# Finer first output pieces, a later row-scale turn, and a reordered expert-pick tail in the raw-semaphore metaformer kernel

A Trainium2 kernel in raw Bass, reviewed for correctness before it was run.

## The reference

~~~python
import numpy as np
import jax
import jax.numpy as jnp
def _softmax(x, axis=-1):
    return jax.nn.softmax(x, axis=axis)
def _gelu(x):
    return jax.nn.gelu(x, approximate=True)
def _silu(x):
    return jax.nn.silu(x)
def _sigmoid(x):
    return jax.nn.sigmoid(x)
def _layernorm(x, axis=-1, eps=1e-05):
    m = jnp.mean(x, axis=axis, keepdims=True)
    v = jnp.var(x, axis=axis, keepdims=True)
    return (x - m) / jnp.sqrt(v + eps)
def _scatter_add(tgt, idx, src, axis=0):
    return tgt.at[idx].add(src)
def _segment_sum(src, seg, n):
    return jax.ops.segment_sum(src, seg, n)
kernel_name = 'mk_metaformer_d1_conv_nchw128_r2_7d71d3'
def setup_inputs(seed: int=0):
    np.random.seed(seed)
    _w = jnp.asarray
    def _rec_inputs():
        import jax
        import jax.numpy as jnp
        _gk = jax.random.key(seed)
        x = 7.22e-05 + 1 * jax.random.normal(jax.random.fold_in(_gk, 1), (16, 64, 32, 32), jnp.float32)
        return x
    x = _rec_inputs()
    def _L0_conv_setup():
        import jax, jax.numpy as jnp
        import numpy as np
        from jax import lax
        def _conv2d_nchw(x, w, pad_h):
            return lax.conv_general_dilated(x, w, window_strides=(1, 1), padding=((pad_h, pad_h), (0, 0)), dimension_numbers=('NCHW', 'OIHW', 'NCHW'))
        key = jax.random.key(seed)
        ks = jax.random.split(key, 7)
        B, C, S, W = (16, 64, 32, 32)
        NH = 64
        return {'image': jax.random.normal(ks[0], (B, C, S, W), dtype=jnp.float32), 'w_itos': jax.random.normal(ks[1], (4 * NH, C, 3, 1), dtype=jnp.float32) * 0.05, 'b_itos': jax.random.normal(ks[2], (4 * NH,), dtype=jnp.float32) * 0.05, 'w_stos': jax.random.normal(ks[3], (4 * NH, NH, 3, 1), dtype=jnp.float32) * 0.05, 'b_stos': jax.random.normal(ks[4], (4 * NH,), dtype=jnp.float32) * 0.05, 'h0': jax.random.normal(ks[5], (NH, W, 1), dtype=jnp.float32), 'c0': jax.random.normal(ks[6], (NH, W, 1), dtype=jnp.float32)}
    _L0_conv_all = _L0_conv_setup()
    _L0_conv_in = {k: v for k, v in _L0_conv_all.items() if k in ('w_itos', 'b_itos', 'w_stos', 'b_stos', 'h0', 'c0')}
    del _L0_conv_all
    def _L0_ffn_setup():
        import jax, jax.numpy as jnp
        import numpy as np
        B, S, D, E, H, O, K = (256, 1024, 64, 32, 256, 64, 8)
        key = jax.random.key(seed)
        k0, k1, k2, k3 = jax.random.split(key, 4)
        x = jax.random.normal(k0, (B, S, D), dtype=jnp.float32)
        gate_w = jax.random.normal(k1, (E, D), dtype=jnp.float32) * (1.0 / np.sqrt(D))
        gate_b = jnp.zeros((E,), dtype=jnp.float32)
        weight1 = jax.random.uniform(k2, (E, D + 1, H), dtype=jnp.float32, minval=-1.0, maxval=1.0) * (1.0 / np.sqrt(D + 1))
        weight2 = jax.random.uniform(k3, (E, H + 1, O), dtype=jnp.float32, minval=-1.0, maxval=1.0) * (1.0 / np.sqrt(H + 1))
        return {'x': x, 'gate_w': gate_w, 'gate_b': gate_b, 'weight1': weight1, 'weight2': weight2}
    _L0_ffn_all = _L0_ffn_setup()
    _L0_ffn_in = {k: v for k, v in _L0_ffn_all.items() if k in ('gate_w', 'gate_b', 'weight1', 'weight2')}
    del _L0_ffn_all
    return {'x': x, 'L0_conv_w_itos': _L0_conv_in['w_itos'], 'L0_conv_b_itos': _L0_conv_in['b_itos'], 'L0_conv_w_stos': _L0_conv_in['w_stos'], 'L0_conv_b_stos': _L0_conv_in['b_stos'], 'L0_conv_h0': _L0_conv_in['h0'], 'L0_conv_c0': _L0_conv_in['c0'], 'L0_ffn_gate_w': _L0_ffn_in['gate_w'], 'L0_ffn_gate_b': _L0_ffn_in['gate_b'], 'L0_ffn_weight1': _L0_ffn_in['weight1'], 'L0_ffn_weight2': _L0_ffn_in['weight2']}
def reference(x, L0_conv_w_itos, L0_conv_b_itos, L0_conv_w_stos, L0_conv_b_stos, L0_conv_h0, L0_conv_c0, L0_ffn_gate_w, L0_ffn_gate_b, L0_ffn_weight1, L0_ffn_weight2):
    import jax
    import jax.numpy as jnp
    def _L0_conv_ref(image, w_itos, b_itos, w_stos, b_stos, h0, c0):
        import jax, jax.numpy as jnp
        import numpy as np
        from jax import lax
        def _conv2d_nchw(x, w, pad_h):
            return lax.conv_general_dilated(x, w, window_strides=(1, 1), padding=((pad_h, pad_h), (0, 0)), dimension_numbers=('NCHW', 'OIHW', 'NCHW'))
        B = image.shape[0]
        mask = jnp.ones_like(w_itos).at[:, :, 2:, :].set(0.0)
        fs = _conv2d_nchw(image, w_itos * mask, pad_h=1) + b_itos[None, :, None, None]
        fs_t = jnp.moveaxis(fs, 2, 0)
        h = jnp.broadcast_to(h0[None], (B,) + h0.shape)
        c = jnp.broadcast_to(c0[None], (B,) + c0.shape)
        def step(carry, f_j):
            h, c = carry
            pre = _conv2d_nchw(h, w_stos, pad_h=1) + b_stos[None, :, None, None] + f_j[..., None]
            i, g, f, o = jnp.split(pre, 4, axis=1)
            c_new = jax.nn.sigmoid(f) * c + jax.nn.sigmoid(i) * jnp.tanh(g)
            h_new = c * jax.nn.sigmoid(o)
            return ((h_new, c_new), h_new)
        _, hs = lax.scan(step, (h, c), fs_t)
        return jnp.moveaxis(hs[..., 0], 0, 2)
    def _L0_ffn_ref(x, gate_w, gate_b, weight1, weight2):
        import jax, jax.numpy as jnp
        import numpy as np
        B, S, D, E, H, O, K = (256, 1024, 64, 32, 256, 64, 8)
        Bn, Sn, Dn = x.shape
        logits = jnp.einsum('bsd,ed->bse', x, gate_w) + gate_b
        probs = jax.nn.softmax(logits, axis=1)
        vals, idx = jax.lax.top_k(probs.transpose(0, 2, 1), K)
        topv = vals.transpose(0, 2, 1)
        topi = idx.transpose(0, 2, 1)
        flat_idx = topi.reshape(Bn, K * E)
        gathered = jnp.take_along_axis(x, flat_idx[:, :, None], axis=1)
        gathered = gathered.reshape(Bn, K, E, Dn)
        pooled = jnp.einsum('bked,bke->bed', gathered, topv)
        ones = jnp.ones((E, Bn, 1), dtype=x.dtype)
        h = jnp.concatenate([pooled.transpose(1, 0, 2), ones], axis=-1)
        h = jax.nn.gelu(jnp.einsum('ebd,edh->ebh', h, weight1), approximate=False)
        h = jnp.concatenate([h, ones], axis=-1)
        out = jnp.einsum('ebh,eho->ebo', h, weight2)
        out = out.transpose(1, 0, 2)
        weighted = jnp.einsum('beo,bke->bkeo', out, topv).reshape(Bn, K * E, O)
        outputs = jnp.zeros((Bn, Sn, O), dtype=x.dtype)
        outputs = outputs.at[jnp.arange(Bn)[:, None], flat_idx].add(weighted)
        return outputs
    def _gn(v, G=32, eps=1e-05):
        B_, C_, H_, W_ = v.shape
        g = v.reshape(B_, G, C_ // G, H_, W_)
        m = jnp.mean(g, axis=(2, 3, 4), keepdims=True)
        s = jnp.var(g, axis=(2, 3, 4), keepdims=True)
        return ((g - m) / jnp.sqrt(s + eps)).reshape(v.shape)
    def _ln_c(v, eps=1e-06):
        m = jnp.mean(v, axis=1, keepdims=True)
        s = jnp.var(v, axis=1, keepdims=True)
        return (v - m) / jnp.sqrt(s + eps)
    def _ln_t(v, eps=1e-05):
        m = jnp.mean(v, axis=-1, keepdims=True)
        s = jnp.var(v, axis=-1, keepdims=True)
        return (v - m) / jnp.sqrt(s + eps)
    def _to_tokens(v):
        B_, C_, H_, W_ = v.shape
        return v.reshape(B_, C_, H_ * W_).transpose(0, 2, 1)
    def _from_tokens(t, like):
        B_, C_, H_, W_ = like.shape
        return t.transpose(0, 2, 1).reshape(B_, C_, H_, W_)
    x = x + _L0_conv_ref(_ln_c(x), L0_conv_w_itos, L0_conv_b_itos, L0_conv_w_stos, L0_conv_b_stos, L0_conv_h0, L0_conv_c0)
    t = _to_tokens(x)
    t = t + _L0_ffn_ref(_ln_t(t), L0_ffn_gate_w, L0_ffn_gate_b, L0_ffn_weight1, L0_ffn_weight2)
    x = _from_tokens(t, x)
    return x
_drawn_inputs = setup_inputs
def setup_inputs(seed=0):
    import zlib
    import numpy as np
    out = dict(_drawn_inputs(seed))
    spreads = {'L0_ffn_gate_b': (0.0, 0.1)}
    factors = {'L0_conv_b_stos': 3.137,
     'L0_ffn_gate_w': 8.0,
     'L0_ffn_weight1': 8.0,
     'L0_ffn_weight2': 8.0}
    for name, (base, spread) in spreads.items():
        noise = np.random.default_rng([zlib.crc32(name.encode()), seed]).standard_normal(out[name].shape)
        drawn = base * np.exp(spread * noise) if base else spread * noise
        out[name] = jnp.asarray(drawn.astype(out[name].dtype))
    for name, factor in factors.items():
        out[name] = (out[name] * factor).astype(out[name].dtype)
    return out
~~~

## The kernel before

This version passed the check below.

Parts that the change does not touch are left out, as marked.

~~~python
from contextlib import ExitStack
import concourse.bass as bass
from concourse import mybir
F32 = mybir.dt.float32
F16 = mybir.dt.float16
ACT = mybir.ActivationFunctionType
ALU = mybir.AluOpType
AX = mybir.AxisListType
B, C, S, W = 16, 64, 32, 32
E, K, H = 32, 8, 256
NB = B // 2
HALF_E = E // 2
COLS = NB * W
RT = 4
TOK = RT * W
NT = S // RT
NG = NB // 2
QUAD = 4
GATES = 4 * C
LAST = S - 1
GATE_ORDER = (3, 2, 0, 1)
O, F, I, G = range(4)
SWAPPED = (I, G)
PAD = W + 2
W_TAPS = ((1, 0), (1, 1), (1, 2), (0, 0), (0, 1))
N_TAPS = len(W_TAPS)
H_TAPS, X_TAPS = range(3), range(3, 5)
ROW_ABOVE, ROW_HERE = 3, 4
EPS_CONV, EPS_FFN = 1e-6, 1e-5
EARLY = 5
BEST_EARLY = ((6, 2), (6, 3), (7, 2))
YS = 4
DMA = 16
BN = 6
MARK = 3.0e38
X_LOADS = ((0, 1), (1, 2), (2, 4), (4, 8))
AHEAD = 3
def half(h):
    return slice(C * h, C * h + C)
def image(g, q):
    return 2 * (QUAD * (g // 2) + q) + g % 2
def wait(eng, sem, value):
    if value > 0:
        eng.wait_ge(sem, value)
def metaformer(nc, x, w_itos, b_itos, w_stos, b_stos, h0, c0, gate_w, gate_b, w1, w2, out, scratch0, scratch1):
    ctx = ExitStack()
    with ctx:
        def sb(name, shape, dt=F32):
            return ctx.enter_context(nc.sbuf_tensor(name, shape, dt))
        def sem(name):
            return ctx.enter_context(nc.semaphore(name))
# ... lines 52 to 118 left out
        psum = [ctx.enter_context(nc.psum_tensor(f"ps{i}", [128, 512], F32)) for i in range(6)]
        ps_end = ctx.enter_context(nc.psum_tensor("ps_end", [128, 2, 512], F32))
# ... lines 121 to 124 left out
        W_BANKS, W_READY = (0, 0, 1, 2, 2), (2, 2, 3, 5, 5)
        PICK_BANKS = psum[4:6] + psum[0:2]
        RB_BANKS = psum[1], psum[3], psum[2], psum[0]
        POOL_BANKS = psum[6], psum[7], psum[2], psum[3]
        IDLE_BANK = psum[7]
        PT_BANK = psum[6]
        HID_BANKS = psum[0:2] + psum[4:6]
        HT_BANKS = psum[2:4] + psum[6:8]
        O_BANKS, OT_BANKS, OB_BANK = psum[0:2], psum[4:6], psum[0]
        Y_BANKS = psum[6:8] + psum[2:4] + [psum[1]] + psum[4:6] + [psum[0]]
# ... lines 135 to 236 left out
        def _(q):
            def load_x(u, halves):
                for h in halves:
                    q.dma_start(xc[half(h), :, u, :], x_cm[h, :, :, u * TOK:u * TOK + TOK]).then_inc(s_x[u], DMA)
            def load_later(n):
                if n < 4:
# ... lines 243 to 252 left out
            def spread_r0(u):
                q.wait_ge(s_r0_kept, u)
                q.dma_start(scratch0[u % 2], r0t[:, u % 2, :]).then_inc(s_r0_stored, DMA)
                q.wait_ge(s_r0_stored, DMA * u)
                wait(q, s_xr, 2 * (u - 1))
                for h in range(2):
                    q.dma_start(rb[half(h), :, :], scratch0[u % 2].rearrange("(b h) t -> h b t", h=2)[h]
                                .partition_broadcast(C)).then_inc(s_rb_in, DMA)
            def spread_r1(u):
                q.wait_ge(s_r1_kept, u + 1)
                wait(q, s_rbf_in, QUAD * DMA * u)
                q.dma_start(scratch1[:, :], r1t[:, :]).then_inc(s_r1_stored, DMA)
                q.wait_ge(s_r1_stored, DMA * (u + 1))
                wait(q, s_scaled_logits, u)
                r_g = scratch1.rearrange("(m q a) t -> q m a t", m=2, a=2)
                for k in range(QUAD):
                    q.dma_start(rbf[E * k:E * k + E, :, :].rearrange("p (m a) t -> p m a t", a=2),
                                r_g[k].partition_broadcast(E)).then_inc(s_rbf_in, DMA)
            for k in range(2):
                q.dma_start(xc[0:C, 4 * k:4 * k + 4, 0, :], x_cm[0, :, 4 * k:4 * k + 4, 0:TOK]).then_inc(s_x0_in[k], DMA)
            for n, w in enumerate((w_itos, w_stos)):
                q.dma_start(w_rows[:, 0, n, :], w[0:128].rearrange("o c k one -> o (c k one)")).then_inc(s_conv_w_in, DMA)
            load_x(1, (0, 1))
            for h in range(2):
                q.dma_start(h_first[half(h), :], h0.rearrange("c w one -> c (w one)")).then_inc(s_init_in, DMA)
                q.dma_start(c_first[half(h), :], c0.rearrange("c w one -> c (w one)")).then_inc(s_init_in, DMA)
            for h in range(2):
                for n, b in enumerate((b_itos, b_stos)):
                    q.dma_start(b_rows[:, n, half(h)], b.rearrange("(g c) -> g c", c=C)).then_inc(s_bias_in, DMA)
            load_x(2, (0, 1))
            for h in range(2):
                q.dma_start(gw_rows[:, half(h)], gate_w).then_inc(s_gate_w_in, DMA)
            for k in range(QUAD):
                q.dma_start(gbias[E * k:E * k + E, :], gate_b.unsqueeze(1)).then_inc(s_gate_w_in, DMA)
            q.dma_start(b2_rows[:, :], w2[:, H, :]).then_inc(s_gate_w_in, DMA)
            for k in range(4):
                q.dma_start(b1_rows[E * k:E * k + E // 4, :], w1[E // 4 * k:E // 4 * k + E // 4, C, :]).then_inc(s_b1_in, DMA)
            load_x(3, (0, 1))
            spread_r0(1)
            for t in range(NT):
                if t > 1:
                    spread_r1(t - 2)
                    load_later(2 * t - 2 if t + 2 < NT else t + 4)
                if t + 2 < NT:
                    spread_r0(t + 2)
                    load_later(t if t < 2 else 2 * t - 1)
            for b in range(NB):
                q.wait_ge(s_y_sum, 2 * b + 2)
                q.dma_start(out_cm[0, :, b, :], ys[b][half(0), :]).then_inc(s_out[0], DMA)
            for h in range(2):
                q.wait_ge(s_out[h], NB * DMA)
        @block.gpsimd
        def _(p):
            p.memset(ident[:, :], 0.0).then_inc(s_const, 1)
            p.wait_ge(s_const, 1)
            p.affine_select(out=ident[:, :], in_=ident[:, :], compare_op=ALU.not_equal, fill=1.0,
                            base=0, pattern=[[-1, 128]], channel_multiplier=1).then_inc(s_const, 1)
            p.memset(pow_exp[:, :], -0.5).then_inc(s_const, 1)
            for par in range(2):
                p.memset(h_hi[par][:, :, :], 0.0).then_inc(s_const, 1)
                p.memset(h_lo[par][:, :, :], 0.0).then_inc(s_const, 1)
            p.memset(x_hi[1][:, RT - 1, :], 0.0).then_inc(s_const, 1)
            p.memset(x_lo[1][:, RT - 1, :], 0.0).then_inc(s_const, 1)
            def residual(t, i):
                n = RT * t + i
                p.wait_ge(s_h_lo, n + 2)
                here = xc[:, :, t, W * i:W * i + W]
                p.tensor_tensor(here, here, h32[:, i % 2, :].rearrange("p (b w) -> p b w", w=W), ALU.add) \
                    .then_inc(s_x1, 1)
            def scale_rows(u, k):
# ... lines 323 to 327 left out
            def lo_of_x(u, k):
                p.wait_ge(s_x_hi, 2 * u + k + 1)
                rows = slice(2 * k, 2 * k + 2)
                p.tensor_tensor(x_lo[u % 2][:, rows, :], xr[:, rows, :, :].rearrange("p s b w -> p s (b w)"),
                                x_hi[u % 2][:, rows, :], ALU.subtract).then_inc(s_x_lo, 1)
            def rsqrt0(u):
                p.wait_ge(s_x_var, 4 * u + 8)
# ... lines 335 to 339 left out
            def rsqrt1(u):
                p.wait_ge(s_x1_var, 4 * u + 4)
                wait(p, s_r1_turned, u - 1)
                p.tensor_tensor(r1[:, u % 2, :], v1[:, 3, :], pow_exp[:, :], ALU.pow).then_inc(s_r1, 1)
            def scale_tokens(u, k):
# ... lines 345 to 350 left out
            for k in range(2):
                p.wait_ge(s_x_var, 4 * k + 4)
                part = slice(8 * k, 8 * k + 8)
                p.tensor_tensor(r0[:, 0, part], v0[:, 3, part], pow_exp[:, part], ALU.pow).then_inc(s_r0, 1)
            p.wait_ge(s_bias_in, 4 * DMA)
            p.tensor_tensor(b_rows[:, 0, :], b_rows[:, 0, :], b_rows[:, 1, :], ALU.add).then_inc(s_bias_sum, 1)
            p.wait_ge(s_bias_sum, 1)
            p.wait_ge(s_init_in, 4 * DMA)
            p.tensor_copy(cell[:, 0, :].rearrange("p (b w) -> p b w", w=W),
                          c_first[:, :].unsqueeze(1).to_broadcast([128, NB, W])).then_inc(s_first_cell, 1)
            p.wait_ge(s_h_hi, 1)
            p.tensor_tensor(h_lo[0][:, :, 1:W + 1], h_first[:, :].unsqueeze(1).to_broadcast([128, NB, W]),
# ... lines 363 to 396 left out
            for k in range(2):
                p.wait_ge(s_x1_var, 4 * NT + 4 * k)
                part = slice(8 * k, 8 * k + 8)
                p.tensor_tensor(r1[:, (NT - 1) % 2, part], v1[:, 3, part], pow_exp[:, part], ALU.pow).then_inc(s_r1, 1)
            for k in range(2):
                p.wait_ge(s_r1, NT + k)
# ... lines 403 to 407 left out
        def _(a):
# ... lines 409 to 414 left out
            def hi_of_x(u, k):
                a.wait_ge(s_xr, 2 * (u - 1) + k + 1)
                rows = slice(2 * k, 2 * k + 2)
                a.activation(x_hi[u % 2][:, rows, :], xr[:, rows, :, :].rearrange("p s b w -> p s (b w)"), ACT.Copy) \
                    .then_inc(s_x_hi, 1)
            def hi_part(slot, par):
                a.activation(h_hi[par][:, :, 1:W + 1], h32[:, slot, :].rearrange("p (b w) -> p b w", w=W), ACT.Copy) \
                    .then_inc(s_h_hi, 1)
            def step(n):
# ... lines 424 to 426 left out
                if n == LAST:
                    a.activation(pmean[:, :], pow_exp[:, 0:NG], ACT.Exp).then_inc(s_exp_table, 1)
                    return
                a.wait_ge(s_pre[I], n + 1)
                wait(a, s_ig, 2 * n)
                a.activation(sg_i[:, :], pre[I][:, 0:COLS], ACT.Sigmoid, bias=bias[:, 0:1]).then_inc(s_sg_i, 1)
                if n == 1:
                    keep_r0t(1)
                a.wait_ge(s_h32, n + 1)
                hi_part(par, 1 - par)
                if i == 0 and t > 1:
                    keep_r1t(t - 2)
                if i == 2 and 0 < t and t + 2 < NT:
                    keep_r0t(t + 2)
                a.wait_ge(s_pre[F], n + 1)
                a.activation(pre[F][:, 0:COLS], pre[F][:, 0:COLS], ACT.Sigmoid, bias=bias[:, 2:3]).then_inc(s_sg_f, 1)
                a.wait_ge(s_pre[G], n + 1)
                a.activation(pre[G][:, 0:COLS], pre[G][:, 0:COLS], ACT.Tanh, bias=bias[:, 1:2]).then_inc(s_th_g, 1)
            def keep_tokens(u):
                for k in range(2):
                    a.wait_ge(s_x1_turned, 2 * u + k + 1)
                    a.activation(xtok[:, u, 8 * k:8 * k + 8, :].rearrange("p b c -> p (b c)"), ps_t[k][:, :], ACT.Copy) \
                        .then_inc(s_xtok, 1)
            def keep_r0t(u):
                a.wait_ge(s_r0_turned, u)
                wait(a, s_r0_stored, DMA * (u - 2))
                a.activation(r0t[:, u % 2, :], ps_r[0:B, 0:TOK], ACT.Copy).then_inc(s_r0_kept, 1)
            def keep_r1t(u):
                a.wait_ge(s_r1_turned, u + 1)
                wait(a, s_r1_stored, DMA * u)
                a.activation(r1t[:, :], ps_r[0:B, 0:TOK], ACT.Copy).then_inc(s_r1_kept, 1)
            def keep_logits(u):
                a.wait_ge(s_logits, u + 1)
                a.activation(lgr[:, u % 2, :, :].rearrange("p (m a) t -> p a m t", a=2),
                             ps_lg.rearrange("p a (m t) -> p a m t", t=TOK), ACT.Copy).then_inc(s_raw_logits, 1)
            for k in range(2):
                a.dma_start(xc[C:2 * C, 4 * k:4 * k + 4, 0, :], x_cm[1, :, 4 * k:4 * k + 4, 0:TOK]).then_inc(s_x0_in[k], DMA)
            for n, w in enumerate((w_itos, w_stos)):
                a.dma_start(w_rows[:, 1, n, :], w[128:256].rearrange("o c k one -> o (c k one)")).then_inc(s_conv_w_in, DMA)
# ... lines 466 to 486 left out
            a.wait_ge(s_const, 7)
            a.activation(h_hi[0][:, :, 1:W + 1], h_first[:, :].unsqueeze(1).to_broadcast([128, NB, W]), ACT.Copy) \
                .then_inc(s_h_hi, 1)
            for n in X_TAPS:
                hi_of_weights(n)
            hi_of_x0()
            a.wait_ge(s_bias_turned, 1)
            a.activation(bias[:, :], pre[G][:, 0:4], ACT.Copy).then_inc(s_bias_kept, 1)
            a.wait_ge(s_bias_kept, 1)
            for t in range(NT):
                step(RT * t)
                if t > 0:
                    keep_tokens(t - 1)
                step(RT * t + 1)
                if 0 < t and t + 1 < NT:
                    hi_of_x(t + 1, 0)
                step(RT * t + 2)
                if t == 0:
                    hi_of_x(1, 0)
                elif t + 1 < NT:
                    hi_of_x(t + 1, 1)
                else:
                    keep_logits(NT - 2)
                step(RT * t + 3)
                if t == 0:
                    keep_r0t(2)
                    hi_of_x(1, 1)
            keep_logits(NT - 1)
            for k in range(4):
                rows = slice(E * k, E * k + E)
                a.activation(row_expert[rows, :, :], ident[rows, E * k:E * k + E // 4].unsqueeze(2).to_broadcast([E, E // 4, E]),
                             ACT.Copy).then_inc(s_row_expert, 1)
            a.wait_ge(s_x1_stats, NT + 1)
# ... lines 520 to 550 left out
            for r in range(2):
                a.activation(pool_t[half(r), :, 0:B].rearrange("p (a n) i -> p a n i", a=2),
                             PT_BANK[0:C, :].rearrange("p (i a r n) -> p r a n i", a=2, r=2, n=E // 4)[:, r, :, :, :],
                             ACT.Copy).then_inc(s_pool_t, 1)
            for k in range(4):
                a.wait_ge(s_hidden, k + 1)
                a.activation(hid[:, 2 * k:2 * k + 2, :].rearrange("p q h -> p (q h)"), HID_BANKS[k][:, :], ACT.Gelu) \
                    .then_inc(s_gelu, 1)
            for m in range(2):
                a.wait_ge(s_o_img, m + 1)
                a.activation(o_img[:, 4 * C * m:4 * C * m + 4 * C], O_BANKS[m][:, 0:4 * C], ACT.Copy) \
                    .then_inc(s_o_img_kept, 1)
            for b in range(NB):
                a.wait_ge(s_y_sum, 2 * b + 2)
                a.dma_start(out_cm[1, :, b, :], ys[b][half(1), :]).then_inc(s_out[1], DMA)
        @block.vector
        def _(v):
            def variances(st, var, s_var, done, eps):
                v.tensor_tensor(var[:, 0, :], st[:, :, 1], st[:, :, 4], ALU.subtract).then_inc(s_var, 1)
                v.scalar_tensor_tensor(var[:, 1, :], st[:, :, 2], C * eps, st[:, :, 5], ALU.add, ALU.add) \
                    .then_inc(s_var, 1)
                v.wait_ge(s_var, done + 1)
                v.scalar_tensor_tensor(var[:, 2, :], var[:, 0, :], 0.25, var[:, 0, :], ALU.mult, ALU.mult) \
                    .then_inc(s_var, 1)
                v.wait_ge(s_var, done + 3)
                v.scalar_tensor_tensor(var[:, 3, :], var[:, 1, :], 1.0 / C, var[:, 2, :], ALU.mult, ALU.add) \
                    .then_inc(s_var, 1)
            def stats0(u, banks, k, a=0, z=8):
# ... lines 579 to 583 left out
            def variances0(u):
                v.wait_ge(s_x_stats, 2 * u + 2)
                wait(v, s_r0, u + 1)
                variances(st0[:, u % 2, :, :], v0, s_x_var, 4 * u + 4, EPS_CONV)
            def scale_tokens0(k):
# ... lines 589 to 603 left out
            def new_state(n):
                par = n % 2
                v.wait_ge(s_sg_o, n + 1)
                v.wait_ge(s_first_cell, 1)
                wait(v, s_cell, n)
                wait(v, s_x1, n - 1)
                v.tensor_tensor(h32[:, par, :], cell[:, par, :], pre[O][:, 0:COLS], ALU.mult).then_inc(s_h32, 1)
            def new_cell(n):
# ... lines 612 to 620 left out
                v.wait_ge(s_ig, 2 * n + 2)
                v.tensor_tensor(cell[:, 1 - par, :], pre[F][:, 0:COLS], ig[:, :], ALU.add).then_inc(s_cell, 1)
            def best_early(g):
                v.wait_ge(s_scaled_logits, EARLY)
                v.max(cands[:, g, 0:K], lg[:, g, 0:EARLY, :].rearrange("p t k -> p (t k)")).then_inc(s_early, 1)
            def stats1(u, a, b):
                v.wait_ge(s_xtok, 2 * u + 2)
# ... lines 628 to 631 left out
            def variances1(u, count):
                v.wait_ge(s_x1_stats, count)
                wait(v, s_r1, u)
                variances(st1, v1, s_x1_var, 4 * u, EPS_FFN)
            def scale_logits(u):
                v.wait_ge(s_logits, u + 1)
                v.wait_ge(s_rbf_in, QUAD * DMA * (u + 1))
                v.tensor_tensor(lg[:, :, u, :].rearrange("p (m a) t -> p a m t", a=2),
                                ps_lg.rearrange("p a (m t) -> p a m t", t=TOK),
                                rbf[:, :, :].rearrange("p (m a) t -> p a m t", a=2), ALU.mult).then_inc(s_scaled_logits, 1)
            def lo_of_weights(n):
                v.wait_ge(s_w_hi, W_READY[n])
# ... lines 644 to 661 left out
            def center_gate():
                v.wait_ge(s_gate_w_in, (2 + QUAD + 1) * DMA)
                v.tensor_reduce(gw_mean[:, :], gw_rows[:, 0:C], AX.X, ALU.add).then_inc(s_gate_centered, 1)
                v.wait_ge(s_gate_centered, 1)
                v.tensor_scalar(gw_mean[:, :], gw_mean[:, :], 1.0 / C, None, ALU.mult).then_inc(s_gate_centered, 1)
# ... lines 667 to 720 left out
            best_early(NG - 1)
            wait(v, s_r1, NT - 1)
            for k in range(2):
                v.wait_ge(s_x1_turned, 2 * NT - 1 + k)
# ... lines 725 to 730 left out
            def tokens(g):
                return lg[:, g, :, :].rearrange("p t k -> p (t k)")
            def best(g):
                v.wait_ge(s_r1_spread, g + 1)
                v.tensor_tensor(lg[:, g, NT - 2:NT, :], lgr[:, :, g, :],
                                RB_BANKS[g][:, 0:2 * TOK].rearrange("p (m t) -> p m t", t=TOK), ALU.mult) \
                    .then_inc(s_last_logits, 1)
                v.wait_ge(s_last_logits, g + 1)
                v.max(cands[:, g, K:2 * K], lg[:, g, EARLY:NT, :].rearrange("p t k -> p (t k)")).then_inc(s_top, 1)
                v.wait_ge(s_top, 2 * g + 1)
                v.max(top[:, g, :], cands[:, g, :]).then_inc(s_top, 1)
            def mark(g):
                v.wait_ge(s_top, 2 * g + 2)
                v.match_replace(marked[:, g % 2, :], top[:, g, :], tokens(g), MARK).then_inc(s_marked, 1)
            def pick(g):
                v.wait_ge(s_exp, g + 1)
                v.wait_ge(s_marked, {0: 1, 2: 3, 3: 4}[g])
# ... lines 748 to 751 left out
                v.wait_ge(s_top_e, 1)
                v.match_replace(exps[g], top_e[:, g, :], tokens(g), 0.0).then_inc(s_marked, 1)
                v.reciprocal(rsum[:, g:g + 1], esum[:, g:g + 1]).then_inc(s_rsum, 1)
            v.wait_ge(s_raw_logits, 2)
            v.wait_ge(s_scaled_logits, NT - 2)
            v.wait_ge(s_early, NG)
            best(0)
            mark(0)
            best(1)
            pick(0)
            best(2)
            unpicked(1)
            mark(2)
            best(3)
            mark(3)
            pick(2)
            pick(3)
            v.wait_ge(s_rsum, NG)
            for g in range(NG):
                v.wait_ge(s_pooled, g + 1)
                v.tensor_scalar(pooled[:, g, :], POOL_BANKS[g][:, 0:C], rsum[:, g:g + 1], None, ALU.mult) \
                    .then_inc(s_centered, 1)
                v.wait_ge(s_centered, 3 * g + 1)
                v.tensor_reduce(pmean[:, g:g + 1], pooled[:, g, :], AX.X, ALU.add).then_inc(s_centered, 1)
                v.wait_ge(s_centered, 3 * g + 2)
                v.scalar_tensor_tensor(pooled[:, g, :], pmean[:, g:g + 1].to_broadcast([128, C]), -1.0 / C,
                                       pooled[:, g, :], ALU.mult, ALU.add).then_inc(s_centered, 1)
            for k in range(4):
                v.wait_ge(s_hid_turned, k + 1)
                v.tensor_copy(hid_t[:, 2 * k:2 * k + 2, :, :].rearrange("p q k j -> p (q k j)"), HT_BANKS[k][:, :]) \
                    .then_inc(s_hid_t, 1)
            for m in range(2):
                v.wait_ge(s_o_turned, m + 1)
                experts = slice(HALF_E * m, HALF_E * m + HALF_E)
                v.tensor_tensor(o_t[:, :, experts].rearrange("p i (q j) -> p i q j", j=QUAD),
                                OT_BANKS[m][0:C, :].rearrange("p (q j i) -> p i q j", q=4, j=QUAD)[:, 0:B, :, :],
                                b2[:, experts].rearrange("p (q j) -> p q j", j=QUAD).unsqueeze(1)
                                .to_broadcast([C, B, 4, QUAD]), ALU.add).then_inc(s_o_t, 1)
            v.wait_ge(s_o_blocks, 1)
            for a, z in ((0, 2), (2, NG)):
                v.tensor_tensor(o_n[:, a:z, :], OB_BANK[:, C * a:C * z].rearrange("p (g c) -> p g c", c=C),
                                rsum[:, a:z].unsqueeze(2).to_broadcast([128, z - a, C]), ALU.mult).then_inc(s_o_n, 1)
            for n in range(2 * NB):
                b, k = n // 2, n % 2
                m, q = b // QUAD, b % QUAD
                v.wait_ge(s_y, 8 * m + (QUAD * k + q if m == 0 else 2 * q + k) + 1)
                v.tensor_tensor(ys[b][:, 512 * k:512 * k + 512], Y_BANKS[QUAD * k + q][:, :],
                                xc[:, b, 4 * k:4 * k + 4, :].rearrange("p t k -> p (t k)"), ALU.add).then_inc(s_y_sum, 1)
        @block.tensor
        def _(pe):
            def turn(out_, in_, rows):
                return pe.transpose(out_, in_, ident[0:rows, 0:rows])
            def products(gates, passes, first, s_done=None):
                for m, (w, tap, data) in enumerate(passes):
                    for gate in gates:
                        for h in range(2):
                            to = half(1 - h) if gate in SWAPPED else half(h)
                            ins = pe.matmul(pre[gate][to, 0:COLS], w[half(h), tap, C * GATE_ORDER[gate]:][:, 0:C],
                                            data[half(h)], start=first and m == 0,
                                            stop=s_done is not None and m == len(passes) - 1)
                        if s_done is not None and m == len(passes) - 1:
                            ins.then_inc(s_done[gate], 1)
            def rows_of_x(n, gates):
                t, i = n // RT, n % RT
                if i % 2 == 0:
                    pe.wait_ge(s_x_hi, 2 * t + 1 + i // 2 if t else 2)
                up = 1 - t % 2 if i == 0 else t % 2
                j = (i - 1) % RT
                if n == 0:
# ... lines 821 to 824 left out
                if i % 2 == 0:
                    pe.wait_ge(s_x_lo, 2 * t + 1 + i // 2 if t else 2)
                products(gates, ((w_hi, ROW_HERE, x_lo[t % 2][:, i, :]), (w_hi, ROW_ABOVE, x_lo[up][:, j, :])),
                         first=False)
# ... lines 829 to 836 left out
            def turn_in(banks, image):
                for k in range(2):
                    for b in range(4):
                        ins = turn(banks[k][:, 128 * b:128 * b + 128], image(4 * k + b), 128)
                    ins.then_inc(s_x_turned, 1)
            def turn_r0(u):
                pe.wait_ge(s_r0, u + 2)
                turn(ps_r[0:B, 0:TOK], r0[:, u % 2, :], 128).then_inc(s_r0_turned, 1)
            def turn_x1(u):
                pe.wait_ge(s_x1, min(RT * (u + 1), LAST))
                if u == NT - 1:
                    pe.wait_ge(s_last_x1, 1)
                wait(pe, s_xtok, 2 * u)
                for k in range(2):
                    pe.wait_ge(s_x_stats, min(2 * (u + AHEAD) + k + 1, 2 * NT))
# ... lines 852 to 854 left out
            def logits(u):
                if u < NT - 1:
                    wait(pe, s_scaled_logits, u)
                else:
                    pe.wait_ge(s_raw_logits, 1)
                for q in range(QUAD):
                    for a in range(2):
                        ins = pe.matmul(ps_lg[E * q:E * q + E, a, :], gw[half(a), :], xc[half(a), q::QUAD, u, :],
                                        start=True, stop=True)
                ins.then_inc(s_logits, 1)
            def turn_r1(u):
                pe.wait_ge(s_r1, u + 1)
                turn(ps_r[0:B, 0:TOK], r1[:, u % 2, :], 128).then_inc(s_r1_turned, 1)
            def inside(t, i):
                if i == 1 and t == 0:
                    pe.wait_ge(s_x_stats, 4)
                    turn_r0(1)
                if i == 0 and t > 1:
                    if t + 1 < NT:
                        pe.wait_ge(s_r0_kept, t + 1)
                    else:
                        pe.wait_ge(s_r1_kept, t - 2)
                    wait(pe, s_scaled_logits, t - 2)
                    turn_r1(t - 2)
                if i == 2 and 0 < t and t + 2 < NT:
                    if t < 2:
                        pe.wait_ge(s_r0_kept, t + 1)
                    else:
                        pe.wait_ge(s_r1_kept, t - 1)
                    wait(pe, s_scaled_logits, t - 1)
                    turn_r0(t + 2)
                if i == 3 and t == 0:
                    pe.wait_ge(s_r0_kept, 1)
                    turn_r0(2)
            def between(t, i):
                if i == 0 and t == 0:
                    pe.wait_ge(s_x[2], 2 * DMA)
                    turn_in(ps_t, lambda b: xc[:, b, 2, :])
                if i == 0 and t > 0:
                    turn_x1(t - 1)
                if i == 3 and t == 0:
                    pe.wait_ge(s_gate_centered, 3)
                    turn(psum[6][:, 256:256 + E], gw_rows[:, :], E)
                    turn(psum[6][0:C, 384:384 + E], b2_rows[:, :], E).then_inc(s_gate_turned, 1)
                if i == 1 and t > 1:
                    pe.wait_ge(s_gate_kept, 2)
                    pe.wait_ge(s_r1_kept, t - 1)
                    logits(t - 2)
                if i == 2 and t == NT - 1:
                    logits(NT - 2)
                if i == 2 and t + AHEAD < NT:
                    wait(pe, s_xtok, 2 * t)
                    pe.wait_ge(s_x_stats, 2 * (t + AHEAD))
                    pe.wait_ge(s_x[t + AHEAD], 2 * DMA)
                    turn_in(ps_t, lambda b: xc[:, b, t + AHEAD, :])
            pe.wait_ge(s_const, 2)
            for k in range(2):
                pe.wait_ge(s_x0_in[k], 2 * DMA)
                for b in range(4):
                    ins = turn(ps_t[k][:, 128 * b:128 * b + 128], xc[:, 4 * k + b, 0, :], 128)
                ins.then_inc(s_x_turned, 1)
            def turn_weights(n):
                w, tap = W_TAPS[n]
                for m in range(2):
                    rows = w_rows[:, m, 1, tap:3 * C:3] if w else w_stack[:, m, n, 0:C]
                    for d in range(2):
                        ins = pe.matmul(ps_weights(n)[half(d), 128 * m:128 * m + 128], rows, ident[:, :], start=True, stop=True)
                ins.then_inc(s_w_turned, 1)
            def turn_x0(k):
# ... lines 924 to 959 left out
            def spread(g, u):
# ... lines 961 to 964 left out
                return ins
            def stay_busy(count):
                for _ in range(count):
                    turn(IDLE_BANK[:, 0:128], ident[:, :], 128)
            pe.wait_ge(s_r1_kept, NT - 2)
            pe.wait_ge(s_r1, NT - 1)
            for g in range(NG):
# ... lines 972 to 979 left out
            def turn_picks(g):
                pe.wait_ge(s_pick[g], 1)
                if g == 1:
                    pe.wait_ge(s_last_logits, NG)
                wait(pe, s_picks_kept, 2 * (g - 1))
                for k in range(2):
                    for m in range(4):
                        ins = turn(PICK_BANKS[2 * (g % 2) + k][:, 128 * m:128 * m + 128], lg[:, g, 4 * k + m, :], 128)
                    ins.then_inc(s_picks_turned, 1)
            def pool(g):
                pe.wait_ge(s_picks_kept, 2 * g + 2)
                pe.wait_ge(s_xtok_scaled, 2 * NT)
                for m in range(NT):
                    for k in range(QUAD):
                        ins = pe.matmul(POOL_BANKS[g][E * k:E * k + E, 0:C], pick_t[:, g % 2, m, E * k:E * k + E],
                                        xtok[:, m, image(g, k), :], start=m == 0,
                                        stop=m == NT - 1)
                ins.then_inc(s_pooled, 1)
            turn_picks(0)
            stay_busy(7)
            pool(0)
            stay_busy(7)
            turn_picks(1)
            stay_busy(7)
            turn_picks(2)
            turn_picks(3)
            for g in range(1, NG):
                pool(g)
            pe.wait_ge(s_b1_in, 4 * DMA)
            pe.wait_ge(s_row_expert, 4)
            def first_bias(m):
                for k in range(4):
                    pe.matmul(HID_BANKS[k][:, H * m:H * m + H],
                              row_expert[E * k:E * k + E // 4, QUAD * m:QUAD * m + QUAD, :].rearrange("p j i -> p (j i)"),
                              b1_rows[E * k:E * k + E // 4, :], start=m == 0, stop=False)
            for g in range(NG):
                if g == NG - 1:
                    first_bias(0)
                pe.wait_ge(s_centered, 3 * g + 3)
                ins = turn(PT_BANK[0:C, 128 * g:128 * g + 128], pooled[:, g, :], 128)
# ... lines 1020 to 1023 left out
            for a in range(2):
                for m in range(2):
                    for r in range(2):
                        k = 2 * a + r
                        for j in range(QUAD):
                            e = E // 4 * a + QUAD * m + j
                            ins = pe.matmul(HID_BANKS[k][E * j:E * j + E, H * m:H * m + H], pool_t[half(r), e, :],
# ... lines 1031 to 1033 left out
            for k in range(4):
# ... lines 1035 to 1038 left out
                ins.then_inc(s_hid_turned, 1)
            for q in range(E // QUAD):
                if q % 2 == 0:
                    pe.wait_ge(s_hid_t, q // 2 + 1)
                for k in range(2):
                    for j in range(QUAD):
                        ins = pe.matmul(O_BANKS[q // 4][E * j:E * j + E, C * (q % 4):C * (q % 4) + C],
                                        hid_t[:, q, k, E * j:E * j + E], w2s[:, QUAD * q + j, k, :],
                                        start=q % 4 + k == 0, stop=q % 4 == 3 and k == 1)
                if q % 4 == 3:
                    ins.then_inc(s_o_img, 1)
            for m in range(2):
                pe.wait_ge(s_o_img_kept, m + 1)
                for q in range(4):
                    ins = turn(OT_BANKS[m][0:C, 128 * q:128 * q + 128], o_img[:, C * (4 * m + q):][:, 0:C], 128)
                ins.then_inc(s_o_turned, 1)
            pe.wait_ge(s_o_t, 2)
            for g in range(NG):
                ins = turn(OB_BANK[:, C * g:C * g + C],
                           o_t[:, QUAD * g:QUAD * g + QUAD, :].rearrange("p i e -> p (i e)"), C)
            ins.then_inc(s_o_blocks, 1)
            def add_y(m, k, q):
                rows = slice(E * q, E * q + E)
                for a in range(2):
                    ins = pe.matmul(Y_BANKS[QUAD * k + q][half(a), :], o_n[rows, 2 * m + a, :],
                                    lg[rows, 2 * m + a, 4 * k:4 * k + 4, :].rearrange("p t k -> p (t k)"),
                                    start=True, stop=True)
                ins.then_inc(s_y, 1)
            for k in range(2):
                pe.wait_ge(s_o_n, k + 1)
                for q in range(QUAD):
                    add_y(0, k, q)
            for q in range(QUAD):
                for k in range(2):
                    pe.wait_ge(s_y_sum, 2 * q + k + 1)
                    add_y(1, k, q)
_INS = ["x", "L0_conv_w_itos", "L0_conv_b_itos", "L0_conv_w_stos", "L0_conv_b_stos", "L0_conv_h0", "L0_conv_c0",
        "L0_ffn_gate_w", "L0_ffn_gate_b", "L0_ffn_weight1", "L0_ffn_weight2"]
def kernel(**inputs):
    import numpy as np
    import concourse.bacc as bacc
    from concourse.bass_utils import run_bass_kernel_spmd
    nc = bacc.Bacc("TRN2", target_bir_lowering=False, num_devices=1)
    arrays, args = {}, []
    for name in _INS:
        a = np.ascontiguousarray(inputs[name])
        arrays[f"in_{name}"] = a
        args.append(nc.dram_tensor(f"in_{name}", a.shape, F32, kind="ExternalInput").ap())
    args.append(nc.dram_tensor("out", (B, C, S, W), F32, kind="ExternalOutput").ap())
    args.append(nc.dram_tensor("scratch0", (2, B, TOK), F32, kind="Internal").ap())
    args.append(nc.dram_tensor("scratch1", (B, TOK), F32, kind="Internal").ap())
# ... lines 1090 to 1093 left out
~~~

## The change

The change shortens the critical path at both ends of the FFN. Image 0's first 512 output tokens are built, added and stored in two 256-token pieces, so the first output DMA can leave earlier; the `s_y`, `s_y_sum` and `s_out` counts shift to match. The transpose and copy of the next row scales (`turn_r0`, `keep_r0t`) move out of the recurrent step into the gap after it. The pick and pool tail is interleaved so that group 2 is picked before group 3 is marked, and `pool(1)` comes before `turn_picks(3)`.

~~~diff
--- before.py
+++ after.py
@@ -30,8 +30,9 @@
 EARLY = 5
 BEST_EARLY = ((6, 2), (6, 3), (7, 2))
 YS = 4
 DMA = 16
+FIRST_PARTS = slice(0, 256), slice(256, 512), slice(512, 1024)
 BN = 6
 MARK = 3.0e38
 X_LOADS = ((0, 1), (1, 2), (2, 4), (4, 8))
 AHEAD = 3
@@ -295,13 +296,16 @@
                     load_later(2 * t - 2 if t + 2 < NT else t + 4)
                 if t + 2 < NT:
                     spread_r0(t + 2)
                     load_later(t if t < 2 else 2 * t - 1)
-            for b in range(NB):
-                q.wait_ge(s_y_sum, 2 * b + 2)
+            for n, part in enumerate(FIRST_PARTS):
+                q.wait_ge(s_y_sum, n + 1)
+                q.dma_start(out_cm[0, :, 0, part], ys[0][half(0), part]).then_inc(s_out[0], DMA)
+            for b in range(1, NB):
+                q.wait_ge(s_y_sum, 2 * b + 3)
                 q.dma_start(out_cm[0, :, b, :], ys[b][half(0), :]).then_inc(s_out[0], DMA)
             for h in range(2):
-                q.wait_ge(s_out[h], NB * DMA)
+                q.wait_ge(s_out[h], (NB + 2) * DMA)
         @block.gpsimd
         def _(p):
             p.memset(ident[:, :], 0.0).then_inc(s_const, 1)
             p.wait_ge(s_const, 1)
@@ -435,10 +439,8 @@
                 a.wait_ge(s_h32, n + 1)
                 hi_part(par, 1 - par)
                 if i == 0 and t > 1:
                     keep_r1t(t - 2)
-                if i == 2 and 0 < t and t + 2 < NT:
-                    keep_r0t(t + 2)
                 a.wait_ge(s_pre[F], n + 1)
                 a.activation(pre[F][:, 0:COLS], pre[F][:, 0:COLS], ACT.Sigmoid, bias=bias[:, 2:3]).then_inc(s_sg_f, 1)
                 a.wait_ge(s_pre[G], n + 1)
                 a.activation(pre[G][:, 0:COLS], pre[G][:, 0:COLS], ACT.Tanh, bias=bias[:, 1:2]).then_inc(s_th_g, 1)
@@ -500,8 +502,10 @@
                 step(RT * t + 1)
                 if 0 < t and t + 1 < NT:
                     hi_of_x(t + 1, 0)
                 step(RT * t + 2)
+                if 0 < t and t + 2 < NT:
+                    keep_r0t(t + 2)
                 if t == 0:
                     hi_of_x(1, 0)
                 elif t + 1 < NT:
                     hi_of_x(t + 1, 1)
@@ -559,10 +563,13 @@
             for m in range(2):
                 a.wait_ge(s_o_img, m + 1)
                 a.activation(o_img[:, 4 * C * m:4 * C * m + 4 * C], O_BANKS[m][:, 0:4 * C], ACT.Copy) \
                     .then_inc(s_o_img_kept, 1)
-            for b in range(NB):
-                a.wait_ge(s_y_sum, 2 * b + 2)
+            for n, part in enumerate(FIRST_PARTS):
+                a.wait_ge(s_y_sum, n + 1)
+                a.dma_start(out_cm[1, :, 0, part], ys[0][half(1), part]).then_inc(s_out[1], DMA)
+            for b in range(1, NB):
+                a.wait_ge(s_y_sum, 2 * b + 3)
                 a.dma_start(out_cm[1, :, b, :], ys[b][half(1), :]).then_inc(s_out[1], DMA)
         @block.vector
         def _(v):
             def variances(st, var, s_var, done, eps):
@@ -760,12 +767,12 @@
             best(1)
             pick(0)
             best(2)
             unpicked(1)
+            best(3)
             mark(2)
-            best(3)
+            pick(2)
             mark(3)
-            pick(2)
             pick(3)
             v.wait_ge(s_rsum, NG)
             for g in range(NG):
                 v.wait_ge(s_pooled, g + 1)
@@ -790,12 +797,17 @@
             v.wait_ge(s_o_blocks, 1)
             for a, z in ((0, 2), (2, NG)):
                 v.tensor_tensor(o_n[:, a:z, :], OB_BANK[:, C * a:C * z].rearrange("p (g c) -> p g c", c=C),
                                 rsum[:, a:z].unsqueeze(2).to_broadcast([128, z - a, C]), ALU.mult).then_inc(s_o_n, 1)
-            for n in range(2 * NB):
+            for n in range(2):
+                v.wait_ge(s_y, n + 1)
+                part = FIRST_PARTS[n]
+                v.tensor_tensor(ys[0][:, part], Y_BANKS[0][:, part], xc[:, 0, 2 * n:2 * n + 2, :].rearrange("p t k -> p (t k)"),
+                                ALU.add).then_inc(s_y_sum, 1)
+            for n in range(1, 2 * NB):
                 b, k = n // 2, n % 2
                 m, q = b // QUAD, b % QUAD
-                v.wait_ge(s_y, 8 * m + (QUAD * k + q if m == 0 else 2 * q + k) + 1)
+                v.wait_ge(s_y, 8 * m + (QUAD * k + q if m == 0 else 2 * q + k) + 2)
                 v.tensor_tensor(ys[b][:, 512 * k:512 * k + 512], Y_BANKS[QUAD * k + q][:, :],
                                 xc[:, b, 4 * k:4 * k + 4, :].rearrange("p t k -> p (t k)"), ALU.add).then_inc(s_y_sum, 1)
         @block.tensor
         def _(pe):
@@ -875,15 +887,8 @@
                     else:
                         pe.wait_ge(s_r1_kept, t - 2)
                     wait(pe, s_scaled_logits, t - 2)
                     turn_r1(t - 2)
-                if i == 2 and 0 < t and t + 2 < NT:
-                    if t < 2:
-                        pe.wait_ge(s_r0_kept, t + 1)
-                    else:
-                        pe.wait_ge(s_r1_kept, t - 1)
-                    wait(pe, s_scaled_logits, t - 1)
-                    turn_r0(t + 2)
                 if i == 3 and t == 0:
                     pe.wait_ge(s_r0_kept, 1)
                     turn_r0(2)
             def between(t, i):
@@ -906,8 +911,15 @@
                     wait(pe, s_xtok, 2 * t)
                     pe.wait_ge(s_x_stats, 2 * (t + AHEAD))
                     pe.wait_ge(s_x[t + AHEAD], 2 * DMA)
                     turn_in(ps_t, lambda b: xc[:, b, t + AHEAD, :])
+                if i == 2 and 0 < t and t + 2 < NT:
+                    if t < 2:
+                        pe.wait_ge(s_r0_kept, t + 1)
+                    else:
+                        pe.wait_ge(s_r1_kept, t - 1)
+                    wait(pe, s_scaled_logits, t - 1)
+                    turn_r0(t + 2)
             pe.wait_ge(s_const, 2)
             for k in range(2):
                 pe.wait_ge(s_x0_in[k], 2 * DMA)
                 for b in range(4):
@@ -999,13 +1011,13 @@
             stay_busy(7)
             pool(0)
             stay_busy(7)
             turn_picks(1)
-            stay_busy(7)
             turn_picks(2)
+            pool(1)
             turn_picks(3)
-            for g in range(1, NG):
-                pool(g)
+            pool(2)
+            pool(3)
             pe.wait_ge(s_b1_in, 4 * DMA)
             pe.wait_ge(s_row_expert, 4)
             def first_bias(m):
                 for k in range(4):
@@ -1056,22 +1068,26 @@
             for g in range(NG):
                 ins = turn(OB_BANK[:, C * g:C * g + C],
                            o_t[:, QUAD * g:QUAD * g + QUAD, :].rearrange("p i e -> p (i e)"), C)
             ins.then_inc(s_o_blocks, 1)
-            def add_y(m, k, q):
+            def add_y(m, k, q, part=slice(0, 4)):
                 rows = slice(E * q, E * q + E)
                 for a in range(2):
-                    ins = pe.matmul(Y_BANKS[QUAD * k + q][half(a), :], o_n[rows, 2 * m + a, :],
-                                    lg[rows, 2 * m + a, 4 * k:4 * k + 4, :].rearrange("p t k -> p (t k)"),
+                    ins = pe.matmul(Y_BANKS[QUAD * k + q][half(a), TOK * part.start:TOK * part.stop], o_n[rows, 2 * m + a, :],
+                                    lg[rows, 2 * m + a, 4 * k:4 * k + 4, :][:, part, :].rearrange("p t k -> p (t k)"),
                                     start=True, stop=True)
                 ins.then_inc(s_y, 1)
-            for k in range(2):
-                pe.wait_ge(s_o_n, k + 1)
-                for q in range(QUAD):
-                    add_y(0, k, q)
+            pe.wait_ge(s_o_n, 1)
+            for part in (slice(0, 2), slice(2, 4)):
+                add_y(0, 0, 0, part)
+            for q in range(1, QUAD):
+                add_y(0, 0, q)
+            pe.wait_ge(s_o_n, 2)
+            for q in range(QUAD):
+                add_y(0, 1, q)
             for q in range(QUAD):
                 for k in range(2):
-                    pe.wait_ge(s_y_sum, 2 * q + k + 1)
+                    pe.wait_ge(s_y_sum, 2 * q + k + 2)
                     add_y(1, k, q)
 _INS = ["x", "L0_conv_w_itos", "L0_conv_b_itos", "L0_conv_w_stos", "L0_conv_b_stos", "L0_conv_h0", "L0_conv_c0",
         "L0_ffn_gate_w", "L0_ffn_gate_b", "L0_ffn_weight1", "L0_ffn_weight2"]
 def kernel(**inputs):
~~~

## The check

The check is the build for the chip, then a run in the instruction-level simulator with its race detector on. The run must end, and the outputs must be finite and agree with the reference within bounds. The ways it can end:

A. it passes
B. a data race: two accesses to the same memory (SBUF, PSUM or DRAM) that nothing orders, a PSUM bank conflict among them
C. a semaphore race: a wait that different increments can meet, or an increment or clear that is not ordered with a wait and can change what the wait sees
D. deadlock or hang: instructions wait on each other for ever, whether the build finds the cycle, the simulator stops, or the run times out
E. NaN or inf turns up in an output or on the way
F. wrong values: finite, but they differ from the reference by more than the check allows
G. a read of memory that was never written or still holds another tile's data, or an access out of bounds
H. the build refuses the kernel: no space, an operand or instruction that the hardware rules do not allow, or a check of the builder such as low-precision accumulation
I. the chip stops the program with an error

## The review, before the run

**Split of the first Y bank (highest risk).** `add_y(0, 0, 0, part)` runs twice on the tensor engine. Both calls write `Y_BANKS[0]`, which is `psum[6]`: first columns 0:256, then columns 256:512. Each call writes partitions 0–63 and then 64–127, and each ends with `then_inc(s_y, 1)`.

VectorE waits `s_y >= n + 1`. With n = 0 it is released after the first call and reads `Y_BANKS[0][:, part]`, columns 0:256 on all 128 partitions. The tensor engine has no wait between its two calls, so it is then writing columns 256:512 of the same bank.

The bytes are disjoint, but the bank and all four quadrants are shared. The Trainium skill's PSUM page says that a TensorE write and a VectorE access to one bank and quadrant collide even at disjoint columns. It says the hardware reports an error rather than arbitrating.

The two accesses really overlap. The second call is two fp32 matmuls of 256 columns issued straight behind the first, and the vector read starts on the first call's increment. No semaphore orders that read against the second call. The next tensor-engine wait that involves VectorE's adds is `s_y_sum >= 2*q + k + 2`, in the m = 1 loop.

The old code released readers a whole bank at a time here. Other places show the same discipline:
- `W_BANKS = (0, 0, 1, 2, 2)` is paired with `W_READY = (2, 2, 3, 5, 5)`, which waits for both results that share a bank.
- `s_o_blocks` is raised once, after all four turns into `OB_BANK`, although VectorE reads that bank in two parts.

**Counts in the output tail.**
- `s_y`: the pieces give 1 and 2, k=0 q=1..3 give 3..5, and k=1 gives 6..9. The wait `QUAD*k + q + 2` matches, and m=1 starts at 10 = 8+0+2.
- `s_y_sum`: the total is 17. Add n ≥ 1 ends at n+2, image b ends at 2b+3, and reuse of a bank for m=1 waits 2q+k+2. All agree.
- `s_out[h]`: 3 + 7 = 10 DMAs, equal to `(NB + 2) * DMA`.
- `FIRST_PARTS` covers 0:256, 256:512 and 512:1024. `xc[:, 0, 2*n:2*n+2, :]` and `lg[...][:, part, :]` each give 256 columns.
- o_n groups 0–1 are ready at `s_o_n` 1. `psum[0]`, last used as `OB_BANK`, is rewritten only after `s_o_n` 2.
- Each piece uses `start=True, stop=True` and nothing accumulates, so the cleared written-bits do not change values.

**`turn_r0` and `keep_r0t`.** Both sides move together.
- PE still waits for `s_r0_kept` or `s_r1_kept` and for `s_scaled_logits >= t-1` before overwriting `ps_r`. The next writer, `turn_r1` in the following t, waits `s_r0_kept >= t+1` in its own t.
- `turn_in` for block t+3 now precedes `turn_r0(t+2)`. Assuming the omitted body of `load_later(n)` loads block n+4 for n < 4, blocks 4..7 are issued at t = 0, 1, 2, 2. None of these loads sits behind the `spread_r0` that now depends on that `turn_in`.
- ACT already waits for `between(t, 0)` after step 4t in `keep_tokens`, so waiting for `between(t, 2)` after step 4t+2 has the same shape. No cycle appears, though parts of the PE loop are not visible.

**Picks and pools.**
- `s_marked` still runs mark(0)=1, unpicked(1)=2, mark(2)=3, mark(3)=4, which matches `{0: 1, 2: 3, 3: 4}`.
- `s_top` rises in VectorE order, so best(3) ahead of mark(2) only makes that wait easier.
- `marked` slots 0 and 1 serve groups 2 and 3 separately.
- `turn_picks(1)` waits for all `s_last_logits`, which frees `psum[0:4]` for picks and pools.
- `pool(1)` needs `s_picks_kept` 4 and now precedes `turn_picks(3)`, so slot 1 of `pick_t` frees earlier. `s_pooled` keeps the order 0..3.
- `IDLE_BANK` and `POOL_BANKS[1]` are both `psum[7]`, written by the tensor engine in order.

**Least trusted place.** The two-piece `add_y` into `Y_BANKS[0]` against VectorE's first add. Values would probably be right in a model that looks only at bytes. A detector that tracks PSUM banks should object.

Chances: A 0.16, B 0.75, C 0.01, D 0.03, E 0.005, F 0.015, G 0.01, H 0.01, I 0.01.

Forecast: B

## The result

The version failed with a data race.

~~~text
PsumBankConflict: PSUM bank conflict (core 0): DVE READ(ps_end) and the earlier PE WRITE(ps_end) both use PSUM bank 6, partitions 0-31, and nothing orders them: the earlier instruction is PE instruction #4367 and engine DVE is only synchronized with PE instructions through #4366. Two engines may not access one 2048-byte PSUM bank within the same 32-partition quadrant at the same time, reads included and whether or not their bytes overlap (here partitions 0-63 on PE and 0-127 on DVE): the bank is one single-ported RAM per partition and the hardware does not arbitrate. On trn2 the NEFF runs to completion and NRT reports TRAINIUM_NC_ERROR_TYPE_PSUM_COLLISION (NRT_EXEC_COMPLETED_WITH_ERR, code 1004), a colliding read can return corrupted data and a colliding Activation or DVE write is mostly dropped; measured for every pairing of a PE write, an Activation read or write and a DVE read or write in one block, clean across quadrants and across banks. Order the two with a semaphore wait, or put them on different banks. (neuron-cc's scheduler fences such pairs, in a pass concourse does not run; Tile serializes the accesses to each PSUM bank.)
Prior Instruction I-6960 :  PE Matmult out=[dt.float32@ps_end_set+256:[[1024, 64], [1, 256]]] in=[dt.float32@lg_set+256:[[4096, 32], [1, 256]], dt.float32@sg_i_set:[[256, 32], [1, 64]]] start_tensor_calc=True stop_tensor_calc=True tile_size=(32, 64) tile_position=(0, 0) 
Current Instruction I-2118 : DVE TensorTensor wait:S[s_y]>=1 out=[dt.float32@tail_room_set:[[4096, 128], [1, 256]]] in=[dt.float32@ps_end_set:[[1024, 128], [1, 256]], dt.float32@xc_set:[[8192, 128], [1, 256]]] op=AluOpType.add  update:S[s_y_sum]++1
~~~

## The repair

A later version passed the same check. Against the failing version:

~~~diff
--- before.py
+++ after.py
@@ -795,19 +795,19 @@
                                 b2[:, experts].rearrange("p (q j) -> p q j", j=QUAD).unsqueeze(1)
                                 .to_broadcast([C, B, 4, QUAD]), ALU.add).then_inc(s_o_t, 1)
             v.wait_ge(s_o_blocks, 1)
             for a, z in ((0, 2), (2, NG)):
                 v.tensor_tensor(o_n[:, a:z, :], OB_BANK[:, C * a:C * z].rearrange("p (g c) -> p g c", c=C),
                                 rsum[:, a:z].unsqueeze(2).to_broadcast([128, z - a, C]), ALU.mult).then_inc(s_o_n, 1)
             for n in range(2):
                 v.wait_ge(s_y, n + 1)
                 part = FIRST_PARTS[n]
-                v.tensor_tensor(ys[0][:, part], Y_BANKS[0][:, part], xc[:, 0, 2 * n:2 * n + 2, :].rearrange("p t k -> p (t k)"),
+                v.tensor_tensor(ys[0][:, part], Y_BANKS[6 - 6 * n][:, part], xc[:, 0, 2 * n:2 * n + 2, :].rearrange("p t k -> p (t k)"),
                                 ALU.add).then_inc(s_y_sum, 1)
             for n in range(1, 2 * NB):
                 b, k = n // 2, n % 2
                 m, q = b // QUAD, b % QUAD
                 v.wait_ge(s_y, 8 * m + (QUAD * k + q if m == 0 else 2 * q + k) + 2)
                 v.tensor_tensor(ys[b][:, 512 * k:512 * k + 512], Y_BANKS[QUAD * k + q][:, :],
                                 xc[:, b, 4 * k:4 * k + 4, :].rearrange("p t k -> p (t k)"), ALU.add).then_inc(s_y_sum, 1)
         @block.tensor
         def _(pe):
@@ -1063,32 +1063,34 @@
                 pe.wait_ge(s_o_img_kept, m + 1)
                 for q in range(4):
                     ins = turn(OT_BANKS[m][0:C, 128 * q:128 * q + 128], o_img[:, C * (4 * m + q):][:, 0:C], 128)
                 ins.then_inc(s_o_turned, 1)
             pe.wait_ge(s_o_t, 2)
             for g in range(NG):
                 ins = turn(OB_BANK[:, C * g:C * g + C],
                            o_t[:, QUAD * g:QUAD * g + QUAD, :].rearrange("p i e -> p (i e)"), C)
             ins.then_inc(s_o_blocks, 1)
-            def add_y(m, k, q, part=slice(0, 4)):
+            def add_y(m, k, q, part=slice(0, 4), bank=None):
                 rows = slice(E * q, E * q + E)
                 for a in range(2):
-                    ins = pe.matmul(Y_BANKS[QUAD * k + q][half(a), TOK * part.start:TOK * part.stop], o_n[rows, 2 * m + a, :],
+                    ins = pe.matmul((bank or Y_BANKS[QUAD * k + q])[half(a), TOK * part.start:TOK * part.stop], o_n[rows, 2 * m + a, :],
                                     lg[rows, 2 * m + a, 4 * k:4 * k + 4, :][:, part, :].rearrange("p t k -> p (t k)"),
                                     start=True, stop=True)
                 ins.then_inc(s_y, 1)
             pe.wait_ge(s_o_n, 1)
-            for part in (slice(0, 2), slice(2, 4)):
-                add_y(0, 0, 0, part)
+            add_y(0, 0, 0, slice(0, 2), Y_BANKS[6])
+            add_y(0, 0, 0, slice(2, 4))
             for q in range(1, QUAD):
                 add_y(0, 0, q)
             pe.wait_ge(s_o_n, 2)
             for q in range(QUAD):
+                if q == 2:
+                    pe.wait_ge(s_y_sum, 1)
                 add_y(0, 1, q)
             for q in range(QUAD):
                 for k in range(2):
                     pe.wait_ge(s_y_sum, 2 * q + k + 2)
                     add_y(1, k, q)
 _INS = ["x", "L0_conv_w_itos", "L0_conv_b_itos", "L0_conv_w_stos", "L0_conv_b_stos", "L0_conv_h0", "L0_conv_c0",
         "L0_ffn_gate_w", "L0_ffn_gate_b", "L0_ffn_weight1", "L0_ffn_weight2"]
 def kernel(**inputs):
     import numpy as np
~~~

## Which parts matter

Each of these was run through the same check:

- only the part of the repair at lines 804 to 804 (from `v.tensor_tensor(ys[0][:, part], Y_BANKS[0][:, part], xc[:, 0, 2 * n:2 `) of the failing version: failed with a data race ("PsumBankConflict: PSUM bank conflict (core 0): DVE READ(ps5) and the earlier PE WRITE(ps5) both use PSUM bank 5, partitions 0-31, and nothing orders them: the earlier instruction is PE instruction #4379 and engine DVE is only synchronized with PE instructions through #4366. Two engines may not access one 2048-byte PSUM bank within the same 32-partition quadrant at the same time, reads included and whether or not their bytes overlap (here partitions 0-63 on PE and 0-127 on DVE): the bank is one single-ported RAM per partition and the hardware does not arb")
- only the part of the repair at lines 1072 to 1075 (from `def add_y(m, k, q, part=slice(0, 4)):`) of the failing version: failed with a data race, as before
- only the part of the repair at lines 1086 to 1086 (from `add_y(0, 1, q)`) of the failing version: failed with a data race, as before
- the repair without its part at lines 804 to 804 (from `v.tensor_tensor(ys[0][:, part], Y_BANKS[0][:, part], xc[:, 0, 2 * n:2 `) of the failing version: failed with a data race, as before
- the repair without its part at lines 1080 to 1081 (from `for part in (slice(0, 2), slice(2, 4)):`) of the failing version: gave wrong values ("output 0 (16, 64, 32, 32): relative error 5.909e-01 (under 2e-2 is asked for); farthest at (0, 23, 0, 12): 53.750728607177734 for -0.9940295815467834")
- the repair without its part at lines 1086 to 1086 (from `add_y(0, 1, q)`) of the failing version: failed with a data race ("PsumBankConflict: PSUM bank conflict (core 0): PE WRITE(ps5) and the earlier PE WRITE(ps5) both use PSUM bank 5, partitions 0-31, and nothing orders them: the earlier instruction is PE instruction #4365 and engine PE is only synchronized with PE instructions through #4364. PSUM collision: two Tensor Engine matmuls from different row tiles (stationary operands at SBUF partitions 0 and 64, tiling mode 32x64) write the same PSUM bank quadrant (partitions 0-63 and 0-63) without ordering. The PE array runs different row tiles of one tiling mode concurrently; ")

## Why

**The fault.** The tensor engine builds the first 512 tokens of images 0 and 8 (`b = 0`, one per half) in two calls with nothing between them:

`for part in (slice(0, 2), slice(2, 4)):`
`add_y(0, 0, 0, part)`

Both calls write `Y_BANKS[0]`, which is `psum[6]`, the tool's `ps_end`, bank 6. Each call is two matmuls: `half(0)` and `half(1)`. The increment of `s_y` rides on the second.

VectorE runs `v.wait_ge(s_y, n + 1)` and then reads `Y_BANKS[0][:, part]`. For n = 0 the wait is `s_y >= 1`, which the first call alone meets. By the message, that orders VectorE after PE instructions through #4366. So #4365 and #4366 are the first call's two matmuls, and #4367 is the second call's `half(0)` matmul. It is printed as writing `ps_end_set+256`, 64 partitions by 256 columns.

VectorE reads columns 0:256 on 128 partitions. The bytes are disjoint, but the bank and quadrant are shared. PE does not wait for `s_y_sum` before the second call, so neither side is ordered. The second read (n = 1, `s_y >= 2`) is free of this: both calls are done, and the next PE writes go to other banks.

**The repair.** It has three functional pieces.
- `add_y(0, 0, 0, slice(0, 2), Y_BANKS[6])` sends the first half to `psum[5]`. The new `bank` parameter exists for this.
- `Y_BANKS[6 - 6 * n]` makes VectorE read `Y_BANKS[6]` (`psum[5]`) for n = 0 and `Y_BANKS[0]` (`psum[6]`) for n = 1.
- `pe.wait_ge(s_y_sum, 1)` at q == 2 guards the second use of `psum[5]`, because `add_y(0, 1, 2)` writes `Y_BANKS[6]`.

The read of half one and the write of half two now use different banks, so this cures the conflict.

**What the part runs show.**
- Reader line alone: the conflict moves to `ps5` and PE #4379. Counting from #4365, two matmuls per call: the pieces take #4365–4368, k=0 q=1..3 take #4369–4374, k=1 q=0 and q=1 take #4375–4378. So #4379 is `add_y(0, 1, 2)` with a = 0, the later owner of that bank.
- Reader line left out: the race as before, since VectorE still reads the bank that PE is filling.
- PE calls left as they were: no race reported, but wrong values. VectorE reads `psum[5]`, where nothing put a product for it. `psum[5]` is also `OT_BANKS[1]`, so its partitions 0–63 had held turned expert outputs. The farthest error, at (0, 23, 0, 12), lies in image 0's first 256 tokens.
- Wait left out: a different conflict, PE against PE on `ps5`. The first half's stationary rows start at partition 0 and those of `add_y(0, 1, 2)` at E * 2 = 64. These are different row tiles writing one bank quadrant. The wait closes this too, because `s_y_sum` reaches 1 only after VectorE has seen `s_y >= 1`.
- Signature change alone, or the wait alone: the race as before.

The moved `turn_r0` and `keep_r0t`, the pick and pool order, the split output DMAs and the shifted counts remain in the passing version. The failure was cured without changing any of them.

**Not settled.** No run shows whether the failing version's numbers would have been right. A PE wait for `s_y_sum >= 1` between the two calls on the one bank should also order them, at the cost of the overlap (not run).

## On a chip

Yes, if the two accesses meet in time, which the code allows. The Trainium skill's PSUM page reports a TensorE write against a VectorE read in one bank and quadrant, disjoint columns included, as ending with status 1004, with colliding reads mostly getting wrong data. The tool message also names code 1004 and says that a colliding read can return corrupted data; this kernel was not run on a chip.

## The review in hindsight

The review was right, in letter and in place. The deciding step was to ask what the wait proves about the whole bank: "With n = 0 it is released after the first call and reads `Y_BANKS[0][:, part]`". It then found "The tensor engine has no wait between its two calls" and looked for any later wait that could order the pair, finding only the one in the m = 1 loop.

It did not let disjoint columns close the question: "The bytes are disjoint, but the bank and all four quadrants are shared." It also set the old whole-bank release against the new half-bank one. The correct increment counts, which it checked and found sound, did not distract from this. No real flaw shows in the argument.

## What to carry to other kernels

When a producer's result is split so that a consumer can start on the first part, check whether the parts share a PSUM bank and quadrant. Disjoint columns do not separate two engines there, and a semaphore count that proves the first part done says nothing of the second write still going to that bank. If one part moves to another bank, check that the bank's earlier accesses are ordered before the new write, and find its next writer and order that after the reader. The same check is needed for matmuls from different row tiles of one tiling mode, which PE program order alone did not satisfy here.
